# A change to a kernel

A Trainium2 kernel in raw Bass. Each change is traced through the code before it is run; then its result is given, and at the end why.

## The inputs

From the reference program:

~~~python
kernel_name = 'mk_conv_attn_hybrid_d4_conv_nchw384_r4_3f19fc'
~~~

The reference program's inputs, by name, type and shape:

~~~text
x: float32 [16, 96, 16, 16]
L0_conv_qkv_w: float32 [288, 96]
L0_conv_proj_w: float32 [96, 96]
L0_conv_proj_b: float32 [96]
L1_conv_Wq: float32 [96, 96]
L1_conv_Wk: float32 [96, 96]
L1_conv_Wv: float32 [96, 96]
L1_conv_head_w: float32 [6, 6]
L1_conv_gamma: float32 [6]
L1_conv_beta: float32 [6]
L1_conv_projW: float32 [96, 96]
L1_conv_projb: float32 [96]
L2_attn_w_attn: float32 [96, 288]
L2_attn_w_proj: float32 [96, 96]
L2_ffn_W1: float32 [384, 96]
L2_ffn_b1: float32 [384]
L2_ffn_W2: float32 [96, 384]
L2_ffn_b2: float32 [96]
L3_attn_qkv_w: float32 [288, 96]
L3_attn_qkv_b: float32 [288]
L3_attn_out_w: float32 [96, 96]
L3_attn_out_b: float32 [96]
L3_ffn_gate_w: float32 [96, 4]
L3_ffn_gate_b: float32 [4]
L3_ffn_w1: float32 [4, 96, 384]
L3_ffn_b1: float32 [4, 384]
L3_ffn_w2: float32 [4, 384, 96]
L3_ffn_b2: float32 [4, 96]
~~~

## The kernel

This version passes the check below. Parts that the changes do not touch are left out, as marked.

~~~python
import numpy as np
from contextlib import ExitStack
import concourse.bass as bass
from concourse import mybir
F32 = mybir.dt.float32
BF16 = mybir.dt.bfloat16
F32R = mybir.dt.float32r
ALU = mybir.AluOpType
ACT = mybir.ActivationFunctionType
AX = mybir.AxisListType
B, C, HH, WW = 16, 96, 16, 16
N = HH * WW
P = 128
NT = B * N // P
TPI = N // P
SB = 8
M = (HH // SB) * (WW // SB)
H0 = 8
NH, HD = 6, 16
QS = HD ** -0.5
HID = 4 * C
NJ = HID // P
NG = 5
GI = B // NG
GT = GI * N
NE = 4
QB = 128.0
QEPS = 1e-5
STK = 16 * 8
START = 1
TR0 = 3
NEG = -1e30
ONE = C
# ... lines 34 to 42 left out
def columns(parts):
    at, where = 0, {}
    for name, n in parts:
        where[name] = (at, at + n)
        at += n
    return where, at
NORM = {"gn0": 1, "gn1": 2, "lnf2": 3, "ln3": 4, "lnf3": 5}
# ... lines 50 to 52 left out
TURN = {"lnf2": 0, "ln3": 8, "lnf3": 16}
LOOP_ADDS = {"xb": B + 2, "q_ps": B + 2, "hi": B + 2, "lo": B + 2, "stacked0": STK * (B // 2 + 1), "stacked1": STK * (B // 2 + 1), "v_ps": B + 1, "v_sb": B + 1,
# ... lines 55 to 61 left out
def hybrid_kernel(nc, x_d, w96_d, w128_d, out_d):
    ctx = ExitStack()
    with ctx:
        def sb(name, shape, dt=F32):
            return ctx.enter_context(nc.sbuf_tensor(name, shape, dt))
        sems = {}
        def sg(name):
            if name not in sems:
                sems[name] = ctx.enter_context(nc.semaphore(name))
            return sems[name]
        def own(l, what):
            return sg(f"l1_{what}" if l == 1 else f"causal_{what}")
        def upto(l, what, count):
            return own(l, what), count + (LOOP_ADDS[what] if l == 3 else 0)
        mix_d = nc.dram_tensor("l1_mix", [B, NH, N, HD], F32, kind="Internal").ap()
        gate_d = nc.dram_tensor("moe_gate", [NE, NT * P], F32, kind="Internal").ap()
# ... lines 78 to 81 left out
        tok_all = sb("tok", [P, TPI + NT, C])
        tok = tok_all[:, TPI:, :]
# ... lines 84 to 92 left out
        chmv = sb("chmv", [P, NT, 2])
# ... lines 94 to 98 left out
        qk = sb("qk", [P, 2, NH // 2, 2, N], F32R)
        vh = sb("vh", [P, 2, TPI, NH, 2 * HD])
        nmax = sb("nmax", [P, 2, 2, TPI])
        orec = sb("orec", [P, B + 1, TPI, NH])
        ob = sb("ob", [P, TPI, C])
        oc = sb("oc", [P, N])
        ee = sb("ee", [P, 3, 2, TPI, N])
        ots = sb("ots", [P, 2, N])
        mixin = sb("mixin", [P, 2, TPI, C])
        mixt = sb("mixt", [P, N])
        w1hl = sb("w1hl", [P, 2, NE * HID], F32R)
        est = sb("est", [P, 2, TPI, NH, 6])
        esq = sb("esq", [P, TPI * NH, 2])
        ssq = sb("ssq", [P, 2, NH])
        var = sb("var", [P, 2, NH])
        half = sb("half", [P, NH])
        vsum = sb("vsum", [P, 2, C])
        sca = sb("sca", [P, 3, NH])
        lnr = sb("lnr", [P, 3, TPI])
        ps = ctx.enter_context(nc.psum_tensor("ps", [P, 8, 512], F32))
        def wa(name, rows=P):
            a, b = C96[name]
            return w96[0:rows, a:b]
        def wb(name, rows=P):
            a, b = C128[name]
            return w128[0:rows, a:b]
        ident = wb("ident")
        def last_dim(ap, n):
            return ap.unsqueeze(ap.ndim).broadcast_to(list(ap.shape) + [n])
        def mid_dim(ap, at, n):
            shape = list(ap.shape)
            return ap.unsqueeze(at).broadcast_to(shape[:at] + [n] + shape[at:])
        bd_w = 2 * M * B + M
        l0_xt = big[:, 0:NT * C].rearrange("p (t c) -> p t c", c=C)
# ... lines 133 to 149 left out
        NS = NE * NJ
        NB = B * N // 512
# ... lines 152 to 165 left out
        def scores_cols(l, qc):
            return N if l == 1 else P * (qc + 1)
        def blocks(l):
            return [(q, t) for t in range(TPI) for q in range(TPI) if l == 1 or t <= q]
        @block.sync
        def _(sp):
            half = B * N // 4
            for i in range(4):
                sp.dma_start(xc[:, i * half:(i + 1) * half], x_d[:, i * half:(i + 1) * half]).then_inc(sg(f"x_loaded{i}"), 16)
            sp.dma_start(w128[:, :], w128_d).then_inc(sg("w128_loaded"), 16)
            sp.dma_start(w96[:, :], w96_d).then_inc(sg("w96_loaded"), 16)
            flat = mix_d.rearrange("i g q d -> (i g q d)").rearrange("(t p c) -> p t c", p=P, c=C)
            for m in range(B):
                sp.wait_ge(sg("l1_out"), m + 1)
                for q in range(TPI):
                    sp.dma_start(mix_d[m, :, q * P:(q + 1) * P, :].rearrange("g q d -> q g d"),
                                 on1[:, q, m + 1, :].rearrange("p (g d) -> p g d", d=HD)).then_inc(sg("l1_stored"), 16)
                sp.wait_ge(sg("l1_stored"), 16 * TPI * (m + 1))
                if m >= 2:
# ... lines 185 to 188 left out
                def stack(n, par):
                    sp.wait_ge(*upto(l, "hi", n + 1))
                    for t, (hq, hk) in enumerate(((0, 0), (0, 1), (1, 0), (1, 1))):
                        if t == 1:
                            sp.wait_ge(*upto(l, "lo", n + 1))
                        parts = hl[:, par, :, :, :].rearrange("c a h x -> c (a h) x")[:, hq:hk + 3:hk + 2 - hq, :]
                        for hh in range(2):
                            r0 = hh * 4 * HD + t * HD
                            sp.dma_start(qk[r0:r0 + HD, par, :, :, :].bitcast(F32),
                                         parts[hh * (C // 2):(hh + 1) * (C // 2)].bitcast(F32)).then_inc(own(l, f"stacked{par}"), 16)
# ... lines 199 to 205 left out
            def load_gates(t):
                sp.dma_start(gates[:, t % 2], gate_d[:, t * 512:(t + 1) * 512].unsqueeze(0).broadcast_to([C, NE, 512])).then_inc(sg(f"moe_gates{t % 2}"), 16)
# ... lines 208 to 219 left out
        def _(pool):
            nc.gpsimd.memset(ones[:, :], 1.0).then_inc(sg("ones_set"), 1)
            nc.gpsimd.memset(l0_bd, 0.0).then_inc(sg("bd_zeroed"), 1)
            nc.gpsimd.memset(xn[:, B * N:], 1.0).then_inc(sg("pad_set"), 1)
            pool.wait_ge(sg("pad_set"), 1)
            pool.sem_inc(sg("zeroed"), START)
            for n, t in enumerate((qh[C:P], xn[C:P, 0:B * N], xb[C:P], kh[C:P], oc[C:P], vh[:, :, :, :, :], qk[:, :, :, :, :].bitcast(F32),
                      tok_all[:, 0:TPI, :], on_all[:, 0:TPI, :])):
                pool.wait_ge(sg("zeroed"), START + n)
                nc.gpsimd.memset(t, 0.0).then_inc(sg("zeroed"), 1)
            pool.wait_ge(sg("zeroed"), START + 9)
            for n, t in enumerate((xn[ONE:ONE + 1, :], xb[ONE:ONE + 1, :, :], oc[ONE:ONE + 1, :], vh[:, :, :, :, HD:HD + 1],
                                   mixt[C:P, :])):
                nc.gpsimd.memset(t, 1.0).then_inc(sg("ones_rows"), 1)
                pool.wait_ge(sg("ones_rows"), n + 1)
            nc.gpsimd.memset(half[:, :], -0.5).then_inc(sg("half_set"), 1)
            pool.wait_ge(sg("w128_loaded"), 16)
            nc.gpsimd.tensor_copy(identb[:, :], ident).then_inc(sg("bf_consts"), 1)
            nc.gpsimd.tensor_copy(maskb[:, :], wb("mask")).then_inc(sg("bf_consts"), 1)
            pool.wait_ge(sg("pad_set"), 1)
            def stage(l, n, par):
                pool.wait_ge(sg("pad_set"), 1)
                nc.gpsimd.tensor_copy(xb[0:C, par, :], xn[0:C, bass.ds(n * N, N)]).then_inc(own(l, "xb"), 1)
            def mix(l, n, par):
                pool.wait_ge(sg("l1_q_sb"), n + 1)
                for g in range(NH):
                    last = nc.gpsimd.tensor_tensor(qh[0:C, par, g, :], qs[:, :], wa("l1_hw", C)[:, g:g + 1].broadcast_to([C, N]), ALU.mult)
                last.then_inc(sg("l1_qmix"), 1)
            chain = [0]
            def link(ins):
                chain[0] += 1
                ins.then_inc(sg("pool_chain"), 1)
                pool.wait_ge(sg("pool_chain"), chain[0])
            def square_sums(m):
                pool.wait_ge(sg("l1_est"), TR0 + 3 * m + 3)
                pool.wait_ge(sg("l1_orec"), m + 2)
                if m >= 2:
                    pool.wait_ge(sg("l1_ssq_ps"), m - 1)
                e = est[:, m % 2].rearrange("p q h (s k) -> p (q h) s k", s=2)
                rec = orec[:, m + 1, :, :].rearrange("p q h -> p (q h)")
                link(nc.gpsimd.tensor_tensor(esq[:, :, :], e[:, :, :, 1], e[:, :, :, 1], ALU.mult))
                link(nc.gpsimd.tensor_scalar(esq[:, :, :], esq[:, :, :], float(N // 2), None, ALU.mult))
                link(nc.gpsimd.tensor_tensor(esq[:, :, :], esq[:, :, :], e[:, :, :, 2], ALU.add))
                link(nc.gpsimd.tensor_tensor(esq[:, :, 0], esq[:, :, 0], esq[:, :, 1], ALU.add))
                link(nc.gpsimd.tensor_tensor(esq[:, :, 0], esq[:, :, 0], rec, ALU.mult))
                link(nc.gpsimd.tensor_tensor(esq[:, :, 0], esq[:, :, 0], rec, ALU.mult))
                nc.gpsimd.tensor_tensor(ssq[:, m % 2, :], esq[:, 0:NH, 0], esq[:, NH:, 0], ALU.add).then_inc(sg("l1_ssq"), 1)
            def scale_outputs(m):
                pool.wait_ge(sg("l1_var"), m + 1)
                o = on1[:, :, m + 1, :].rearrange("p q (g d) -> p q g d", d=HD)
                rs, add, vo = sca[:, 0, :], sca[:, 1, :], vsum[:, m % 2, :].rearrange("p (g d) -> p g d", d=HD)
                link(nc.gpsimd.tensor_tensor(rs, var[:, m % 2, :], half[:, :], ALU.pow))
                link(nc.gpsimd.tensor_tensor(rs, rs, wb("l1_gamma"), ALU.mult))
                link(nc.gpsimd.tensor_scalar(add, rs, -1.0 / N, None, ALU.mult))
                link(nc.gpsimd.tensor_tensor(add, add, wb("l1_beta"), ALU.add))
                nc.gpsimd.tensor_tensor(o, o, mid_dim(last_dim(rs, HD), 1, TPI), ALU.mult)
                link(nc.gpsimd.tensor_tensor(vo, vo, last_dim(add, HD), ALU.mult))
                nc.gpsimd.tensor_tensor(o, o, mid_dim(vo, 1, TPI), ALU.add).then_inc(sg("l1_out"), 1)
            def inverse_deviation(m):
                pool.wait_ge(sg("l1_stats"), m + 1)
                if m >= 1:
                    pool.wait_ge(sg("l1_normed"), m)
                mean, v = (chmv[:, m * TPI:(m + 1) * TPI, a] for a in range(2))
                link(nc.gpsimd.tensor_scalar(lnr[:, 2, :], v, 1e-5, None, ALU.add))
                link(nc.gpsimd.tensor_tensor(lnr[:, 0, :], lnr[:, 2, :], half[:, 0:TPI], ALU.pow))
                link(nc.gpsimd.tensor_tensor(lnr[:, 1, :], mean, lnr[:, 0, :], ALU.mult))
                nc.gpsimd.tensor_scalar(lnr[:, 1, :], lnr[:, 1, :], -1.0, None, ALU.mult).then_inc(sg("l1_scale"), 1)
            for l in (1, 2, 3):
                pool.wait_ge(sg("w96_loaded"), 16)
                if l == 1:
                    pool.wait_ge(sg("l0_res"), 8)
                    nc.gpsimd.memset(et[:, 3:NH], 1.0).then_inc(sg("et_set"), 1)
                for n in range(2):
                    pool.wait_ge(sg(f"l{l}_xn"), (n + 1, B, 1)[l - 1])
                    stage(l, n, n)
                if l == 1:
                    for n in range(2):
                        mix(l, n, n)
                    pool.wait_ge(sg("l1_xn"), B)
                if l == 3:
                    nc.gpsimd.tensor_copy(w2hl[:, 0, :], wb("f3_w2")).then_inc(sg("f3_w2hi"), 1)
                    pool.wait_ge(sg("f3_w2hi"), 1)
                    nc.gpsimd.tensor_tensor(w2hl[:, 1, :], wb("f3_w2"), w2hl[:, 0, :].bitcast(F32), ALU.subtract).then_inc(sg("f3_w2lo"), 1)
                if l == 1:
                    pool.wait_ge(sg("half_set"), 1)
                    for i in range(B + 4):
                        if i < B:
                            pool.wait_ge(sg("l1_v_ps"), i + 1)
                            stage(l, i + 2, i % 2)
                        if i >= 4:
                            inverse_deviation(i - 4)
                        if 2 <= i < B + 2:
                            scale_outputs(i - 2)
                        if i < B:
                            pool.wait_ge(sg("l1_s_ps"), i * 3 + 3)
                            mix(l, i + 2, i % 2)
                        if 1 <= i < B + 1:
                            square_sums(i - 1)
                else:
                    with pool.Fori(0, B // 2) as it:
                        for par in range(2):
                            i = it * 2 + par
                            pool.wait_ge(*upto(l, "v_ps", i + 1))
                            stage(l, i + 2, par)
                if l == 1:
                    nc.gpsimd.tensor_copy(w1hl[:, 0, :], wa("f3_w1")).then_inc(sg("f3_whi"), 1)
                    pool.wait_ge(sg("f3_whi"), 1)
                    nc.gpsimd.tensor_tensor(w1hl[:, 1, :], wa("f3_w1"), w1hl[:, 0, :].bitcast(F32), ALU.subtract).then_inc(sg("f3_wlo"), 1)
                if l == 3:
                    pool.wait_ge(*upto(l, "et0", START + 3 * B))
                    pool.wait_ge(*upto(l, "et1", START + 3 * B))
                    pool.wait_ge(*upto(l, "added", B + 1 + START))
                if l == 2:
                    for step in F2_DVE:
                        if step[0] in "ay":
                            k, g = "ay".index(step[0]), int(step[1])
                            pool.wait_ge(sg(f"f2_amax{k}"), g + 1)
                            nc.gpsimd.partition_all_reduce(amax[:, 2 * k + 1, g:g + 1], amax[:, 2 * k, g:g + 1], P,
                                                           bass.bass_isa.ReduceOp.max).then_inc(sg(f"f2_gmax{k}"), 1)
            def add_expert(k):
                x = xc[:, (k // NE) * 512:(k // NE + 1) * 512]
                pool.wait_ge(sg("moe_gated"), k + 1)
                if k == 0:
                    pool.wait_ge(sg("xres"), 8)
                else:
                    pool.wait_ge(sg("moe_sum"), k)
                nc.gpsimd.tensor_tensor(x, ytmp[:, k % 2, :], x, ALU.add).then_inc(sg("moe_sum"), 1)
# ... lines 347 to 349 left out
        def _(act):
            for name in ["l1_et0", "l1_et1", "causal_et1"]:
                act.sem_inc(sg(name), START)
            def norm_sqrt(name, rows, cols):
                act.wait_ge(sg("norm_ve"), NORM[name])
                nc.scalar.activation(st[0:rows, 3, 0:cols], st[0:rows, 2, 0:cols], ACT.Sqrt).then_inc(sg("norm_sd"), 1)
            def norm_tail(name):
                norm_sqrt(name, P, NT)
                act.wait_ge(sg("norm_scale"), TURN[name] // 8 + 1)
                for g in range(9):
                    if g < 8:
                        t = 4 * g + 3
                        nc.scalar.activation(on[:, t, :], tok[:, t, :], ACT.Identity, bias=st[:, 6, t:t + 1],
                                             scale=st[:, 5, t:t + 1]).then_inc(sg("ln_ta"), 1)
                    if g >= 1:
                        act.wait_ge(sg("ln_t_ps"), TURN[name] + g)
                        nc.scalar.activation(xn[0:C, (g - 1) * 512:g * 512], ps[0:C, 4 + (g - 1) % 4, :], ACT.Copy).then_inc(sg("xn_copied"), 1)
# ... lines 367 to 371 left out
            act.wait_ge(sg("l0_dve"), L0_DVE["l0_logit"])
            nc.scalar.activation(aff[:, :, :], a0[:, :, :], ACT.Exp, scale=C ** -0.5).then_inc(sg("l0_act"), 1)
            nc.scalar.activation(st[:, 5, :], st[:, 4, :], ACT.Exp, scale=-C ** -0.5).then_inc(sg("l0_act"), 1)
            act.wait_ge(sg("l0_ps"), L0_PS["l0_qkv_ps"])
            nc.scalar.activation(qkv0[:, :, :], ps[0:C, 2, 0:3 * B * M].rearrange("p (a b) -> p a b", a=3), ACT.Copy).then_inc(sg("l0_act"), 1)
            act.wait_ge(sg("l0_dve"), L0_DVE["l0_sc"])
            nc.scalar.activation(pr2[:, :, :, :], pr[:, :, :, :], ACT.Exp, scale=(C // H0) ** -0.5).then_inc(sg("l0_act"), 1)
            act.wait_ge(sg("l0_ps"), L0_PS["l0_proj_ps"])
            nc.scalar.activation(s64[:, 5, :], ps[0:C, 0, 0:B * M], ACT.Identity, bias=wa("l0_pb", C)).then_inc(sg("l0_act"), 1)
            act.wait_ge(sg("l0_ps"), L0_PS["l0_stft_ps"])
            nc.scalar.activation(stft[:, :], ps[0:B * M, 1, 0:C], ACT.Copy).then_inc(sg("l0_act"), 1)
# ... lines 383 to 385 left out
            def copy_probs(l, k, h, hh):
                w = len(blocks(l)) * P
                act.wait_ge(*upto(l, "tr", TR0 + 2 * k + hh + 1))
                nc.scalar.activation(et[:, h, 0:w], ps[:, 4 + hh, 0:w], ACT.Copy).then_inc(own(l, f"et{hh}"), 1)
            def exps(l, k, kp, ke):
                act.wait_ge(*upto(l, "max", k + 1))
                if not isinstance(k, int) or k > 0:
                    act.wait_ge(*upto(l, "tr", TR0 + 2 * k - 4))
                    if l == 1:
                        act.wait_ge(sg("l1_est"), TR0 + k - 2)
                for hh in range(2):
                    for qc in range(TPI):
                        w = scores_cols(l, qc)
                        src = ps[:, 2 * kp + hh, qc * N:qc * N + w]
                        last = nc.scalar.activation(ee[:, ke, hh, qc, 0:w], src, ACT.Exp, bias=nmax[:, kp, hh, qc:qc + 1])
                    last.then_inc(own(l, "exp"), 1)
            def queries(l, n, par, m=0):
                act.wait_ge(*upto(l, "q_ps", n + 1))
                if l == 1:
                    if not isinstance(n, int) or n > 0:
                        act.wait_ge(sg("l1_qmix"), n)
                    nc.scalar.activation(qs[:, :], ps[0:C, 7, 0:N], ACT.Copy, scale=QS).then_inc(sg("l1_q_sb"), 1)
                    nc.scalar.activation(kh[0:C, par, :], ps[0:C, 7, N:2 * N], ACT.Copy).then_inc(sg("l1_k_sb"), 1)
                else:
                    if not isinstance(n, int) or l == 3:
                        act.wait_ge(*upto(l, f"stacked{par}", m * STK))
                    nc.scalar.activation(hl[:, par, :, 0, :], ps[0:C, 7, :].rearrange("p (a t) -> p a t", a=2), ACT.Copy).then_inc(own(l, "hi"), 1)
            def outputs_to_sbuf(l, i):
                act.wait_ge(*upto(l, "av", i + 2))
                nc.scalar.activation(ots[0:C, :, :], ps[0:C, 6, :].rearrange("p (a t) -> p a t", a=2), ACT.Copy).then_inc(own(l, "ot"), 1)
            def outputs_by_channel(l, i):
                act.wait_ge(*upto(l, "oc_ps", i + 2))
                nc.scalar.activation(oc[0:C, :], ps[0:C, 6, 0:N], ACT.Copy).then_inc(own(l, "oc"), 1)
            def mixed_tokens(i):
                m = i - 4
                if 0 <= m < B:
                    act.wait_ge(sg("l1_y_ps"), m + 1)
                    nc.scalar.activation(tok[:, m * TPI:(m + 1) * TPI, :], ps[:, 7, 0:TPI * C].rearrange("p (t c) -> p t c", c=C),
                                         ACT.Copy).then_inc(sg("l1_tok"), 1)
                m = i - 5
                if 0 <= m < B:
                    act.wait_ge(sg("l1_t_ps"), m + 1)
                    nc.scalar.activation(xn[0:C, m * N:(m + 1) * N], ps[0:C, 7, TPI * C:TPI * C + N], ACT.Copy).then_inc(sg("l2_xn"), 1)
            def normed_tokens(i):
                m = i - 4
                if 0 <= m < B:
                    act.wait_ge(sg("l1_scale"), m + 1)
                    act.wait_ge(sg("l1_tok"), m + 1)
                    if m >= 1:
                        act.wait_ge(sg("l1_t_ps"), m)
                    for t in range(TPI):
                        last = nc.scalar.activation(ob[:, t, :], tok[:, m * TPI + t, :], ACT.Identity, bias=lnr[:, 1, t:t + 1], scale=lnr[:, 0, t:t + 1])
                    last.then_inc(sg("l1_normed"), 1)
            for l in (1, 2, 3):
                if l == 1:
                    norm_sqrt("gn1", C, B)
                if l == 3:
                    norm_tail("ln3")
                    act.wait_ge(sg("xn_copied"), TURN["ln3"] + 8)
                    act.sem_inc(sg("l3_xn"), 1)
                queries(l, 0, 0)
                queries(l, 1, 1)
                exps(l, 0, 0, 0)
                def unit(j, k, i):
                    u, par = j % 3, j // 3
                    if l > 1 and u == 2:
                        outputs_by_channel(l, i - 1)
                    exps(l, k + 1, (j + 1) % 2, (u + 1) % 3)
                    if u == 0:
                        outputs_to_sbuf(l, i - 1)
                    if l == 1 and u == 0:
                        mixed_tokens(i)
                    if l == 1 and u == 1:
                        queries(l, i + 2, par)
                    if l > 1 and u == 0:
                        queries(l, i + 2, par, (k - j) // 6 + 1 if isinstance(k, int) else it + 1)
                    if l == 1 or u == 1:
                        copy_probs(l, k, 2 * u, 0)
                    if l == 1 or u != 0:
                        copy_probs(l, k, 2 * u + 1, 1)
                    if l == 1 and u == 1:
                        normed_tokens(i)
                if l == 1:
                    for i in range(B):
                        for u in range(3):
                            unit(i % 2 * 3 + u, 3 * i + u, i)
                else:
                    with act.Fori(0, B // 2) as it:
                        for j in range(6):
                            unit(j, it * 6 + j, it * 2 + j // 3)
                outputs_to_sbuf(l, B - 1)
                if l > 1:
                    outputs_by_channel(l, B - 1)
                if l == 1:
                    for i in range(B, B + 5):
                        mixed_tokens(i)
                        normed_tokens(i)
                if l == 2:
                    act.wait_ge(sg("f2_z"), 1)
                    for g in range(NG):
                        n = HID // NG
                        nc.scalar.activation(wa("f2_w1", C)[:, g * n:(g + 1) * n], wa("f2_w1", C)[:, g * n:(g + 1) * n], ACT.Sign,
                                             bias=s64[:, 1, g:g + 1]).then_inc(sg("f2_w1s"), 1)
                    for g in range(NG):
                        n = C // NG
                        v = wb("f2_w2").rearrange("p (j o) -> p j o", j=NJ)[:, :, g * n:(g + 1) * n]
                        nc.scalar.activation(v, v, ACT.Sign, bias=amax[:, 3, g:g + 1]).then_inc(sg("f2_w2s"), 1)
                    norm_tail("lnf2")
                    act.sem_inc(sg("f2_y1"), 6)
                    for step in F2_ACT:
                        g = int(step[1])
                        if step[0] == "c":
# ... lines 498 to 509 left out
            def split_high(t):
                if t >= 2:
                    act.wait_ge(sg("moe_h_ps"), NS * (t - 1))
                nc.scalar.activation(xhl[:, t % 2, 0, :], xn[:, t * 512:(t + 1) * 512], ACT.Copy).then_inc(sg("moe_xhi"), 1)
# ... lines 514 to 518 left out
            act.wait_ge(sg("f3_gl"), 1)
            nc.scalar.activation(gate[:, 1, :, :], gate[:, 0, :, :], ACT.Exp).then_inc(sg("f3_gexp"), 1)
            for n in range(NS * NB):
                act.wait_ge(sg("moe_h_ps"), n + 1)
# ... lines 523 to 531 left out
        def _(pe):
# ... lines 533 to 535 left out
            def group_sums(name):
                pe.wait_ge(sg("gn_mv"), NORM[name])
                mm(ps[0:C, 0, 0:B], wb("avg3", C), chmv[0:C, 0:B, 0], start=True, stop=True).then_inc(sg("gn_mg"), 1)
                pe.wait_ge(sg("gn_e"), NORM[name])
                mm(ps[0:C, 0, B:2 * B], wb("avg3", C), st[0:C, 1, 0:B], start=True, stop=True).then_inc(sg("gn_vg"), 1)
            def normed_to_channels(name, after=None):
                for g in range(8):
                    pe.wait_ge(sg("ln_tn"), TURN[name] + g + 1)
# ... lines 544 to 620 left out
            def project_qk(l, n, par):
                pe.wait_ge(*upto(l, "xb", n + 1))
                if not isinstance(n, int) or n >= 2:
                    pe.wait_ge(*upto(l, "v_sb", n - 1))
                    parts_ready(l, n - 1)
                mm(ps[0:C, 7, 0:N], wa(f"l{l}_q"), xb[:, par, :], start=True, stop=True)
                mm(ps[0:C, 7, N:2 * N], wa(f"l{l}_k"), xb[:, par, :], start=True, stop=True).then_inc(own(l, "q_ps"), 1)
            def parts_ready(l, n):
                for what in ("q_sb", "k_sb") if l == 1 else ("hi", "lo"):
                    if l == 1:
                        pe.wait_ge(sg(f"l1_{what}"), n + 1)
                    else:
                        pe.wait_ge(*upto(l, what, n + 1))
            def project_v(l, n, par):
                for t in range(TPI):
                    last = mm(ps[:, 7, t * C:(t + 1) * C], xb[:, par, t * P:(t + 1) * P], wa(f"l{l}_v"), start=True, stop=True)
                last.then_inc(own(l, "v_ps"), 1)
            def outputs(l, i):
                pe.wait_ge(*upto(l, "ot", i + 2))
                for q in range(TPI):
                    for g in range(2):
                        a = (q * 2 + g) * C
                        last = nc.tensor.transpose(ps[:, 6, a:a + C], ots[0:C, g, q * P:(q + 1) * P], wb("ident", C)[:, 0:C])
                last.then_inc(own(l, "oq"), 1)
            def outputs_back(l, i):
                pe.wait_ge(*upto(l, "on", i + 2))
                for q in range(TPI):
                    last = nc.tensor.transpose(ps[0:C, 6, q * P:(q + 1) * P], ob[:, q, :], ident)
                last.then_inc(own(l, "oc_ps"), 1)
            def project_outputs(l, i):
                pe.wait_ge(*upto(l, "oc", i + 2))
                for q in range(TPI):
                    last = mm(ps[:, 7, q * C:(q + 1) * C], oc[0:ONE + 1, q * P:(q + 1) * P], wa(f"l{l}_p", ONE + 1), start=True, stop=True)
                last.then_inc(own(l, "out_ps"), 1)
            def weigh_values(l, par, g):
                for tc in range(TPI):
                    q0 = 0 if l == 1 or tc == 0 else P
                    for r in range(3):
                        last = mm(ps[32 * r:32 * (r + 1), 6, g * N + q0:(g + 1) * N], vh[:, par, tc, 3 * g + r, :],
                                  et[:, 3 * g + r, tc * N:tc * N + N - q0], start=(tc == 0), stop=(tc == TPI - 1))
                return last
            def keys_ready(l, n, m, par):
                if l == 1:
                    pe.wait_ge(sg("l1_qmix"), n + 1)
                    pe.wait_ge(sg("l1_k_sb"), n + 1)
                else:
                    pe.wait_ge(*upto(l, f"stacked{par}", (m + 1) * STK))
            def output_sums(m, copied):
                if 0 <= m < B:
                    pe.wait_ge(sg("l1_ot"), copied)
                    pe.wait_ge(sg("l1_ssq"), m + 1)
                    pe.wait_ge(sg("l1_xsum"), 1)
                    mm(ps[:, 6, 4 * C:5 * C], xsr[:, m, :], wa("l1_v", C), start=True, stop=True)
                    mm(ps[:, 6, 5 * C:5 * C + NH], ones[:, :], ssq[:, m % 2, :], start=True, stop=True).then_inc(sg("l1_ssq_ps"), 1)
            def mixed_to_channels(m):
                if 0 <= m < B:
                    pe.wait_ge(sg("l1_mixed"), 16 * (m + 1))
                    for t in range(TPI):
                        last = nc.tensor.transpose(ps[0:C, 7, TPI * C + t * P:TPI * C + (t + 1) * P], mixin[:, m % 2, t, :], ident)
                    last.then_inc(sg("l1_mt_ps"), 1)
            def project_mixed(m):
                if 0 <= m < B:
                    pe.wait_ge(sg("l1_mt"), m + 1)
                    pe.wait_ge(sg("l1_v_sb"), min(m + 5, B + 1))
                    for t in range(TPI):
                        a = (m * TPI + t) * P
                        mm(ps[:, 7, t * C:(t + 1) * C], mixt[0:ONE + 1, t * P:(t + 1) * P], wa("l1_p", ONE + 1), start=True, stop=False)
                        last = mm(ps[:, 7, t * C:(t + 1) * C], xc[:, a:a + P], wb("ident", C)[:, 0:C], start=False, stop=True)
                    last.then_inc(sg("l1_y_ps"), 1)
            def normed_back(m):
                if 0 <= m < B:
                    pe.wait_ge(sg("l1_normed"), m + 1)
                    pe.wait_ge(sg("l1_v_sb"), min(m + 6, B + 1))
                    if m + 1 < B:
                        pe.wait_ge(sg("l1_mt"), m + 2)
                    for t in range(TPI):
                        last = nc.tensor.transpose(ps[0:C, 7, TPI * C + t * P:TPI * C + (t + 1) * P], ob[:, t, :], ident)
                    last.then_inc(sg("l1_t_ps"), 1)
            def bank_read(i):
                if i >= 4:
                    pe.wait_ge(sg("l1_tok"), i - 3)
                if i >= 5:
                    pe.wait_ge(sg("l2_xn"), i - 4)
            for l in (1, 2, 3):
# ... lines 705 to 724 left out
                def unit(j, k, i):
# ... lines 726 to 762 left out
                    if u == 2:
                        if l == 1:
# ... lines 765 to 767 left out
                            if i >= 2:
                                pe.wait_ge(sg("l1_var"), i - 1)
                        else:
                            pe.wait_ge(*upto(l, "oc", i + 1))
# ... lines 772 to 787 left out
                if l == 1:
# ... lines 789 to 797 left out
                    pe.wait_ge(sg("l2_xn"), B)
                    pe.wait_ge(sg("l1_var"), B)
                if l > 1:
                    outputs_back(l, B - 1)
                    pe.wait_ge(*upto(l, "v_sb", B + 1))
                    project_outputs(l, B - 1)
                pe.wait_ge(*upto(l, "max", 3 * B + 2))
                pe.wait_ge(*upto(l, "exp", 6 * B + 2))
                pe.wait_ge(*upto(l, "v_sb", B + 1))
# ... lines 807 to 845 left out
            def gate_logits(g):
                pe.wait_ge(sg("xn_copied"), TURN["lnf3"] + g + 1)
                for t in range(4 * g, 4 * g + 4):
                    last = mm(ps[:, 0, t * NE:(t + 1) * NE], xn[:, t * P:(t + 1) * P], wa("f3_gate"), start=True, stop=True)
                last.then_inc(sg("f3_gl_ps"), 1)
            pe.wait_ge(sg("xres"), 8)
            normed_to_channels("lnf3", gate_logits)
            def hidden(n):
                t, s = n // NS, n % NS
                if s == 0:
                    pe.wait_ge(sg("moe_x"), t + 1)
                if n >= 4:
                    pe.wait_ge(sg("moe_hi"), n - 3)
                for k, (w, x) in enumerate(((0, 0), (0, 1), (1, 0))):
                    last = mm(ps[:, 4 + n % 4, :], w1hl[:, w, s * P:(s + 1) * P], xhl[:, t % 2, x, :], start=(k == 0), stop=(k == 2))
                last.then_inc(sg("moe_h_ps"), 1)
            def expert_out(n):
                t, s = n // NS, n % NS
                e, j = s // NJ, s % NJ
                pe.wait_ge(sg("moe_hi"), n + 1)
                pe.wait_ge(sg("moe_lo"), n + 1)
                if j == 0 and t >= 1:
                    pe.wait_ge(sg("moe_gated"), NE * (t - 1) + e + 1)
                for k, (w, h) in enumerate(((0, 0), (1, 0), (0, 1))):
                    last = mm(ps[0:C, e, :], w2hl[:, w, s * C:(s + 1) * C], hhl[:, n % 4, h, :],
                              start=(j == 0 and k == 0), stop=(j == NJ - 1 and k == 2))
                last.then_inc(sg("moe_y"), 1)
            LAG = 3
# ... lines 874 to 886 left out
        def _(dve):
# ... lines 888 to 890 left out
            V = nc.vector
            chain = [0]
            def link(ins):
                chain[0] += 1
                ins.then_inc(sg("dve_chain"), 1)
                dve.wait_ge(sg("dve_chain"), chain[0])
            def group_norm(name):
# ... lines 898 to 909 left out
                link(V.tensor_tensor(st[0:C, 1, 0:B], st[0:C, 0, 0:B], st[0:C, 0, 0:B], ALU.mult))
                V.tensor_tensor(st[0:C, 1, 0:B], st[0:C, 1, 0:B], chmv[0:C, 0:B, 1], ALU.add).then_inc(sg("gn_e"), 1)
                dve.wait_ge(sg("gn_vg"), NORM[name])
                V.tensor_scalar(st[0:C, 2, 0:B], ps[0:C, 0, B:2 * B], 1e-5, None, ALU.add).then_inc(sg("norm_ve"), 1)
                dve.wait_ge(sg("norm_sd"), NORM[name])
                link(V.reciprocal(st[0:C, 5, 0:B], st[0:C, 3, 0:B]))
# ... lines 916 to 919 left out
            def token_stats(tiles):
                for t in tiles:
                    last = V.bn_stats(chst[:, t, :], tok[:, t, :])
                link(last)
                for t in tiles:
                    last = V.bn_aggr(chmv[:, t, :], chst[:, t, :])
                return last
            def layer_norm(name):
                if name != "ln3":
                    link(token_stats(range(NT)))
                V.tensor_scalar(st[:, 2, :], chmv[:, :, 1], 1e-5, None, ALU.add).then_inc(sg("norm_ve"), 1)
                dve.wait_ge(sg("norm_sd"), NORM[name])
                link(V.reciprocal(st[:, 5, :], st[:, 3, :]))
# ... lines 933 to 942 left out
            link(V.tensor_reduce(out=stf[:, :].rearrange("p (g w) -> p g w", w=WW // SB),
                                 in_=rowsum[:, :].rearrange("p (g h w) -> p g w h", h=SB, w=WW // SB), axis=AX.X, op=ALU.add))
            V.tensor_scalar(stf[:, :], stf[:, :], 1.0 / (SB * SB), None, ALU.mult).then_inc(sg("l0_dve"), 1)
            dve.wait_ge(sg("l0_ps"), L0_PS["l0_logit_ps"])
            lg = ps[:, 1, 0:NT * M].rearrange("p (t m) -> p t m", m=M)
            link(V.tensor_reduce(out=st[:, 4, :], in_=lg, axis=AX.X, op=ALU.max))
            link(V.tensor_scalar(st[:, 4, :], st[:, 4, :], 0.0, None, ALU.max))
            V.tensor_tensor(a0[:, :, :], lg, last_dim(st[:, 4, :], M), ALU.subtract).then_inc(sg("l0_dve"), 1)
            dve.wait_ge(sg("l0_act"), L0_ACT["l0_exp"])
            link(V.tensor_reduce(out=st[:, 6, :], in_=aff[:, :, :], axis=AX.X, op=ALU.add))
# ... lines 953 to 972 left out
            pr2_f = pr2[:, :, :, :].rearrange("p i m n -> p (i m) n")
            V.tensor_tensor(pr_f, sc, last_dim(s64[:, 3, :], M), ALU.subtract).then_inc(sg("l0_dve"), 1)
            dve.wait_ge(sg("l0_act"), L0_ACT["l0_sexp"])
            link(V.tensor_reduce(out=s64[:, 3, :], in_=pr2_f, axis=AX.X, op=ALU.add))
# ... lines 977 to 984 left out
            def maxima(l, k, kp):
                dve.wait_ge(*upto(l, "s_ps", k + 1))
                if l == 1:
                    src = ps[:, 2 * kp:2 * kp + 2, :].rearrange("p h (q t) -> p (h q) t", q=TPI)
                    last = V.tensor_reduce(out=nmax[:, kp, :, :].rearrange("p h q -> p (h q)"), in_=src, axis=AX.X, op=ALU.max, negate=True)
                else:
                    for qc in range(TPI):
                        last = V.tensor_reduce(out=nmax[:, kp, :, qc], in_=ps[:, 2 * kp:2 * kp + 2, qc * N:qc * N + scores_cols(l, qc)],
                                               axis=AX.X, op=ALU.max, negate=True)
                last.then_inc(own(l, "max"), 1)
            def keys(l, n, par, m=0):
                if l > 1:
                    dve.wait_ge(*upto(l, "hi", n + 1))
                    if not isinstance(n, int) or l == 3:
                        dve.wait_ge(*upto(l, f"stacked{par}", m * STK))
                    V.tensor_tensor(hl[:, par, :, 1, :], ps[0:C, 7, :].rearrange("p (a t) -> p a t", a=2), hl[:, par, :, 0, :].bitcast(F32), ALU.subtract).then_inc(own(l, "lo"), 1)
            def values(l, n, par):
                dve.wait_ge(*upto(l, "v_ps", n + 1))
                if not isinstance(n, int) or n > 0:
                    dve.wait_ge(*upto(l, "av", n))
                src = ps[:, 7, 0:TPI * C].rearrange("p (t h d) -> p t h d", t=TPI, d=HD)
                V.tensor_copy(vh[:, par, :, :, 0:HD], src).then_inc(own(l, "v_sb"), 1)
            def normalise_outputs(l, i):
                dve.wait_ge(*upto(l, "oq", i + 2))
                src = ps[:, 6, 0:4 * C].rearrange("p (q h d) -> p q h d", q=TPI, d=2 * HD)
                at = i + 1 if isinstance(i, int) else bass.ds(i + 1, 1)
                rec = orec[:, at, :, :] if isinstance(i, int) else orec[:, at, :, :].rearrange("p a q h -> p (a q) h")
                V.reciprocal(rec, src[:, :, :, HD]).then_inc(own(l, "orec"), 1)
                dve.wait_ge(*upto(l, "orec", i + 2))
                for q in range(TPI):
# ... lines 1015 to 1020 left out
            def add_outputs(l, i):
                dve.wait_ge(*upto(l, "out_ps", i + 2))
                tv = tok_all[:, bass.ds(i * TPI + TPI, TPI), :]
                V.tensor_tensor(tv, ps[:, 7, 0:TPI * C].rearrange("p (t c) -> p t c", c=C), tv, ALU.add).then_inc(own(l, "added"), 1)
            def variance(m):
                if 0 <= m < B:
                    dve.wait_ge(sg("l1_ssq_ps"), m + 1)
                    if m >= 2:
                        dve.wait_ge(sg("l1_out"), m - 1)
                    V.tensor_copy(vsum[:, m % 2, :], ps[:, 6, 4 * C:5 * C])
                    V.tensor_scalar(var[:, m % 2, :], ps[:, 6, 5 * C:5 * C + NH], 1.0 / (N * N), 1e-5 - 1.0 / (N * N),
                                    ALU.mult, ALU.add).then_inc(sg("l1_var"), 1)
            def mixed_copy(m):
                if 0 <= m < B:
                    dve.wait_ge(sg("l1_mt_ps"), m + 1)
                    if m >= 1:
                        dve.wait_ge(sg("l1_y_ps"), m)
                    V.tensor_copy(mixt[0:C, :], ps[0:C, 7, TPI * C:TPI * C + N]).then_inc(sg("l1_mt"), 1)
            def mixed_stats(m):
                if 0 <= m < B:
                    dve.wait_ge(sg("l1_tok"), m + 1)
                    token_stats(range(m * TPI, (m + 1) * TPI)).then_inc(sg("l1_stats"), 1)
            for l in (1, 2, 3):
                if l == 1:
# ... lines 1045 to 1062 left out
                    def copy_probs(hh):
                        w = len(blocks(l)) * P
                        dve.wait_ge(*upto(l, "tr", TR0 + 2 * k + hh + 1))
                        V.tensor_copy(et[:, 2 * u + hh, 0:w], ps[:, 4 + hh, 0:w]).then_inc(own(l, f"et{hh}"), 1)
# ... lines 1067 to 1124 left out
                    def quant_scale(k, g):
                        dve.wait_ge(sg(f"f2_gmax{k}"), g + 1)
                        m, q = amax[:, 2 * k + 1, g:g + 1], amax[:, 2 * k, g:g + 1]
                        link(V.tensor_scalar(m, m, QEPS, None, ALU.add))
                        link(V.reciprocal(q, m))
                        link(V.tensor_scalar(q, q, QB, None, ALU.mult))
# ... lines 1131 to 1194 left out
            def split_low(t):
                dve.wait_ge(sg("moe_xhi"), t + 1)
                V.tensor_tensor(xhl[:, t % 2, 1, :], xn[:, t * 512:(t + 1) * 512], xhl[:, t % 2, 0, :].bitcast(F32), ALU.subtract).then_inc(sg("moe_x"), 1)
            def gate_expert(k):
                t, e = k // NE, k % NE
                dve.wait_ge(sg("moe_y"), NJ * (k + 1))
                if e == 0:
                    dve.wait_ge(sg(f"moe_gates{t % 2}"), 16 * (t // 2 + 1))
                if k >= 2:
                    dve.wait_ge(sg("moe_sum"), k - 1)
                V.scalar_tensor_tensor(out=ytmp[:, k % 2, :], in0=ps[0:C, e, :], scalar=wa("f3_b2", C)[:, e:e + 1], in1=gates[:, t % 2, e, :],
                                       op0=ALU.add, op1=ALU.mult).then_inc(sg("moe_gated"), 1)
# ... lines 1207 to 1219 left out
def kernel(**inputs):
    from concourse import bacc
    from concourse.bass_utils import run_bass_kernel_spmd
    def get(name):
        return np.asarray(inputs[name])
    def with_bias(w, bias):
        return np.concatenate([w, bias.reshape(1, -1)])
# ... lines 1227 to 1229 left out
    def by_side(w):
        return w.reshape(-1, NH // 2, 2, HD).transpose(0, 2, 3, 1).reshape(-1, C)
# ... lines 1232 to 1244 left out
    def rows(v):
        return np.broadcast_to(v.reshape(1, -1), (P, v.size))
    def padded(m):
        out = np.zeros((P, m.shape[1]), m.dtype)
        out[:m.shape[0]] = m
        return out
# ... lines 1251 to 1267 left out
    args = [nc.dram_tensor(n, a.shape, mybir.dt.from_np(a.dtype), kind="ExternalInput").ap() for n, a in arrays.items()]
    out = nc.dram_tensor("out", [C, B * N], F32, kind="ExternalOutput").ap()
# ... lines 1270 to 1273 left out
~~~

## The check

Each version is built for the chip and then run in the instruction-level simulator with its race detector on. The run must end, and the outputs must be finite and agree with the reference within bounds. A version can fail by a data race, a semaphore race, a deadlock, NaN or inf, wrong values, a read of memory that it has not written, or a refusal by the build. The simulator fills memory that was never written with NaN and refuses most reads of bytes that still belong to an earlier tile.

## Change 1, to the kernel above

~~~diff
--- before.py
+++ after.py
@@ -111,10 +111,10 @@
         esq = sb("esq", [P, TPI * NH, 2])
         ssq = sb("ssq", [P, 2, NH])
         var = sb("var", [P, 2, NH])
-        half = sb("half", [P, NH])
+        eps = sb("eps", [P, 1])
         vsum = sb("vsum", [P, 2, C])
-        sca = sb("sca", [P, 3, NH])
-        lnr = sb("lnr", [P, 3, TPI])
+        sca = sb("sca", [P, 2, 2, NH])
+        lnr = sb("lnr", [P, TPI])
         ps = ctx.enter_context(nc.psum_tensor("ps", [P, 8, 512], F32))
         def wa(name, rows=P):
             a, b = C96[name]
@@ -232,7 +232,7 @@
                                    mixt[C:P, :])):
                 nc.gpsimd.memset(t, 1.0).then_inc(sg("ones_rows"), 1)
                 pool.wait_ge(sg("ones_rows"), n + 1)
-            nc.gpsimd.memset(half[:, :], -0.5).then_inc(sg("half_set"), 1)
+            nc.gpsimd.memset(eps[:, :], 1e-5).then_inc(sg("eps_set"), 1)
             pool.wait_ge(sg("w128_loaded"), 16)
             nc.gpsimd.tensor_copy(identb[:, :], ident).then_inc(sg("bf_consts"), 1)
             nc.gpsimd.tensor_copy(maskb[:, :], wb("mask")).then_inc(sg("bf_consts"), 1)
@@ -265,25 +265,23 @@
                 link(nc.gpsimd.tensor_tensor(esq[:, :, 0], esq[:, :, 0], rec, ALU.mult))
                 nc.gpsimd.tensor_tensor(ssq[:, m % 2, :], esq[:, 0:NH, 0], esq[:, NH:, 0], ALU.add).then_inc(sg("l1_ssq"), 1)
             def scale_outputs(m):
-                pool.wait_ge(sg("l1_var"), m + 1)
+                pool.wait_ge(sg("l1_rs"), m + 1)
                 o = on1[:, :, m + 1, :].rearrange("p q (g d) -> p q g d", d=HD)
-                rs, add, vo = sca[:, 0, :], sca[:, 1, :], vsum[:, m % 2, :].rearrange("p (g d) -> p g d", d=HD)
-                link(nc.gpsimd.tensor_tensor(rs, var[:, m % 2, :], half[:, :], ALU.pow))
+                rs, add, vo = sca[:, m % 2, 0, :], sca[:, m % 2, 1, :], vsum[:, m % 2, :].rearrange("p (g d) -> p g d", d=HD)
                 link(nc.gpsimd.tensor_tensor(rs, rs, wb("l1_gamma"), ALU.mult))
                 link(nc.gpsimd.tensor_scalar(add, rs, -1.0 / N, None, ALU.mult))
                 link(nc.gpsimd.tensor_tensor(add, add, wb("l1_beta"), ALU.add))
                 nc.gpsimd.tensor_tensor(o, o, mid_dim(last_dim(rs, HD), 1, TPI), ALU.mult)
                 link(nc.gpsimd.tensor_tensor(vo, vo, last_dim(add, HD), ALU.mult))
                 nc.gpsimd.tensor_tensor(o, o, mid_dim(vo, 1, TPI), ALU.add).then_inc(sg("l1_out"), 1)
-            def inverse_deviation(m):
-                pool.wait_ge(sg("l1_stats"), m + 1)
+            def normed_tokens(m):
+                pool.wait_ge(sg("l1_scale"), m + 1)
                 if m >= 1:
-                    pool.wait_ge(sg("l1_normed"), m)
-                mean, v = (chmv[:, m * TPI:(m + 1) * TPI, a] for a in range(2))
-                link(nc.gpsimd.tensor_scalar(lnr[:, 2, :], v, 1e-5, None, ALU.add))
-                link(nc.gpsimd.tensor_tensor(lnr[:, 0, :], lnr[:, 2, :], half[:, 0:TPI], ALU.pow))
-                link(nc.gpsimd.tensor_tensor(lnr[:, 1, :], mean, lnr[:, 0, :], ALU.mult))
-                nc.gpsimd.tensor_scalar(lnr[:, 1, :], lnr[:, 1, :], -1.0, None, ALU.mult).then_inc(sg("l1_scale"), 1)
+                    pool.wait_ge(sg("l1_t_ps"), m)
+                for t in range(TPI):
+                    last = nc.gpsimd.tensor_scalar(ob[:, t, :], tok[:, m * TPI + t, :], chmv[:, m * TPI + t, 0:1], lnr[:, t:t + 1],
+                                                   ALU.subtract, ALU.mult)
+                last.then_inc(sg("l1_normed"), 1)
             for l in (1, 2, 3):
                 pool.wait_ge(sg("w96_loaded"), 16)
                 if l == 1:
@@ -301,13 +299,12 @@
                     pool.wait_ge(sg("f3_w2hi"), 1)
                     nc.gpsimd.tensor_tensor(w2hl[:, 1, :], wb("f3_w2"), w2hl[:, 0, :].bitcast(F32), ALU.subtract).then_inc(sg("f3_w2lo"), 1)
                 if l == 1:
-                    pool.wait_ge(sg("half_set"), 1)
                     for i in range(B + 4):
                         if i < B:
                             pool.wait_ge(sg("l1_v_ps"), i + 1)
                             stage(l, i + 2, i % 2)
                         if i >= 4:
-                            inverse_deviation(i - 4)
+                            normed_tokens(i - 4)
                         if 2 <= i < B + 2:
                             scale_outputs(i - 2)
                         if i < B:
@@ -426,19 +423,31 @@
                 if 0 <= m < B:
                     act.wait_ge(sg("l1_t_ps"), m + 1)
                     nc.scalar.activation(xn[0:C, m * N:(m + 1) * N], ps[0:C, 7, TPI * C:TPI * C + N], ACT.Copy).then_inc(sg("l2_xn"), 1)
-            def normed_tokens(i):
+            logs = [0]
+            def inverse_deviation(i):
                 m = i - 4
                 if 0 <= m < B:
-                    act.wait_ge(sg("l1_scale"), m + 1)
-                    act.wait_ge(sg("l1_tok"), m + 1)
+                    act.wait_ge(sg("l1_stats"), m + 1)
                     if m >= 1:
-                        act.wait_ge(sg("l1_t_ps"), m)
-                    for t in range(TPI):
-                        last = nc.scalar.activation(ob[:, t, :], tok[:, m * TPI + t, :], ACT.Identity, bias=lnr[:, 1, t:t + 1], scale=lnr[:, 0, t:t + 1])
-                    last.then_inc(sg("l1_normed"), 1)
+                        act.wait_ge(sg("l1_normed"), m)
+                    nc.scalar.activation(lnr[:, :], chmv[:, m * TPI:(m + 1) * TPI, 1], ACT.Ln, bias=eps[:, :]).then_inc(sg("l1_logs"), 1)
+                    logs[0] += 1
+                    act.wait_ge(sg("l1_logs"), logs[0])
+                    nc.scalar.activation(lnr[:, :], lnr[:, :], ACT.Exp, scale=-0.5).then_inc(sg("l1_scale"), 1)
+            def inverse_root(i):
+                m = i - 2
+                if 0 <= m < B:
+                    act.wait_ge(sg("l1_var"), m + 1)
+                    rs = sca[:, m % 2, 0, :]
+                    nc.scalar.activation(rs, var[:, m % 2, :], ACT.Ln).then_inc(sg("l1_logs"), 1)
+                    logs[0] += 1
+                    act.wait_ge(sg("l1_logs"), logs[0])
+                    nc.scalar.activation(rs, rs, ACT.Exp, scale=-0.5).then_inc(sg("l1_rs"), 1)
             for l in (1, 2, 3):
                 if l == 1:
                     norm_sqrt("gn1", C, B)
+                    act.wait_ge(sg("eps_set"), 1)
+                    nc.scalar.preload_act_table_set("natural_log_exp_and_others")
                 if l == 3:
                     norm_tail("ln3")
                     act.wait_ge(sg("xn_copied"), TURN["ln3"] + 8)
@@ -457,6 +466,7 @@
                         mixed_tokens(i)
                     if l == 1 and u == 1:
                         queries(l, i + 2, par)
+                        inverse_deviation(i)
                     if l > 1 and u == 0:
                         queries(l, i + 2, par, (k - j) // 6 + 1 if isinstance(k, int) else it + 1)
                     if l == 1 or u == 1:
@@ -464,7 +474,7 @@
                     if l == 1 or u != 0:
                         copy_probs(l, k, 2 * u + 1, 1)
                     if l == 1 and u == 1:
-                        normed_tokens(i)
+                        inverse_root(i)
                 if l == 1:
                     for i in range(B):
                         for u in range(3):
@@ -479,7 +489,8 @@
                 if l == 1:
                     for i in range(B, B + 5):
                         mixed_tokens(i)
-                        normed_tokens(i)
+                        inverse_deviation(i)
+                        inverse_root(i)
                 if l == 2:
                     act.wait_ge(sg("f2_z"), 1)
                     for g in range(NG):
~~~

### Trace

1. Hunks in order.
 - Allocation: `half` [P,6] becomes `eps` [P,1], `sca` becomes [P,2,2,NH], `lnr` becomes [P,TPI].
 - Pool setup: `half_set` becomes `eps_set`, with value 1e-5.
 - `scale_outputs`: waits `l1_rs` instead of `l1_var`, loses the pow, uses slot m%2 of `sca`.
 - Pool `inverse_deviation` becomes `normed_tokens`, writing `ob` and incrementing `l1_normed`.
 - Pool loop: the call is swapped and the `half_set` wait goes.
 - ACT `normed_tokens` becomes `inverse_deviation` (Ln, Exp into `lnr`) and `inverse_root` (Ln, Exp into `sca`), with `l1_logs`, `l1_scale`, `l1_rs`.
 - ACT: waits `eps_set` and preloads a table set; calls go into unit u == 1 and into the tail.

2. Sizes. B = 16, N = 256, TPI = 2, NT = 32. Per partition `half` falls from 24 to 4 bytes, `sca` grows from 72 to 96, `lnr` falls from 24 to 8. Growth is nil, so space needs no sum. Two semaphore names are added net (`l1_logs`, `l1_rs`). The total of names cannot be formed from the printed lines.

3. Is `eps` written before ACT reads it? Pool's memset stands behind only its own `zeroed` and `ones_rows` waits, and `act.wait_ge(sg("eps_set"), 1)` precedes every Ln. Pool waits on nothing from ACT before it, so neither a hole nor a cycle appears.

4. Operands. `chmv[:, m*TPI:(m+1)*TPI, 1]` is [128,2] and matches `lnr[:, :]`; bias `eps` is [128,1]. On Pool, `chmv[..., 0:1]` and `lnr[:, t:t+1]` are both [128,1] F32 scalars, and nothing is in PSUM. The arithmetic is (tok − mean)·exp(−0.5·ln(v+1e-5)), equal to the former scale and bias. The table set named in the preload holds both exp and ln according to the Trainium skill, with copy as filler in every set. The skill says nothing of the method `preload_act_table_set`, so its existence is a residual uncertainty only.

5. Can Ln meet a non-positive value? `var` is ssq/65536 + 1e-5 − 1/65536. Each softmax row has sum of squares at least 1/256, so 256 rows give ssq of at least 1 per head, and var is at least about 1e-5 apart from rounding. Rounding of a ratio near 1.5e-5 is about 1e-12. The logarithm stays finite, and `var` is filled on all 128 partitions, because `ones` has 128 columns.

6. Same-engine chains on ACT. Ln increments `l1_logs`, `logs[0]` goes up, and ACT waits for that exact count before Exp reads the same bytes. Only ACT increments `l1_logs`, in program order: the first Ln is `inverse_root(2)` with count 1; at i = 4 `inverse_deviation` comes first, then `inverse_root`. No other increment can meet those waits.

7. `sca` reuse. ACT at m = 2 writes slot 0 while Pool may still use slot 0 of m = 0? ACT waits `l1_var` ≥ 3; DVE's `variance(2)` first waits `l1_out` ≥ 1, the last Pool instruction of `scale_outputs(0)`. That closes it for every m ≥ 2. For `var` and `vsum`, the same `l1_out` follows `l1_rs`, which follows ACT's Ln read of `var`. Pool's `vsum` read is now behind `l1_rs`, which is behind `l1_var`, whose instruction follows the `vsum` copy on DVE's FIFO.

8. `lnr` and `ob` reuse. ACT for m = 1 waits `l1_normed` ≥ 1, so Pool has read `lnr` of m = 0. Pool for m = 1 waits `l1_t_ps` ≥ 1 before rewriting `ob`, which PE reads in `normed_back(0)`. The increment is on t = 1 only; each Q7 core finishes its share of t = 0 before t = 1, and completion needs all eight cores. The dropped `l1_tok` wait survives: `l1_scale` follows `l1_stats`, which follows DVE's `l1_tok` wait. `chmv` of each m occupies its own tiles.

9. PSUM bank 7: `normed_back(m)` writes columns 192 to 447 after `l1_normed` ≥ m+1. Formerly that came from ACT after its bank 7 reads in the same iteration. Does the move lose this? `l1_scale` is incremented at i = m+4, u = 1, after `mixed_tokens(i)` and `queries(i + 2)` in ACT's strict FIFO, so the order carries through Pool. Only `copy_probs` has moved behind it, which reads banks 4 and 5, with its own `et0`/`et1` counts.

10. Deadlock, first trips. i = 2: ACT, at the end of u = 1, waits `l1_var` ≥ 1. That needs `l1_ssq_ps` 1, which needs Pool's `square_sums(0)` at Pool iteration 1. Pool iteration 1 needs `l1_s_ps` 6 and `l1_q_sb` 4 (ACT i = 1, u = 1), all earlier. PE itself demands `l1_var` ≥ i − 1 at u == 2 of the same i, so variance(0) is due by that point.

11. Deadlock, middle trip i = 8. ACT `inverse_deviation` m = 4 waits `l1_stats` 5 (after `l1_tok` 5, from ACT's u = 0) and `l1_normed` 4 (Pool iteration 7). Pool iteration 7 needs `l1_scale` 4 and `l1_rs` 6, both given by ACT at i = 7. Pool iteration 8 runs `stage(10)` before `normed_tokens(4)`, so `queries(10)`, which needs `xb`, is not held by the new wait; its `l1_qmix` 10 comes from Pool iteration 7. `inverse_root(8)` waits `l1_var` 7, whose `square_sums(6)` ends Pool iteration 7. Before, ACT already waited at u = 1 for a value derived from `l1_stats`; only u = 1's `copy_probs` now stands behind it. The places of `mixed_stats`, `variance` and `output_sums` in the DVE and PE units are left out, so this cannot be closed fully; no printed line makes a cycle.

12. Tail. ACT i = 16: `inverse_deviation` m = 12, `inverse_root` m = 14; Pool i = 16: `normed_tokens(12)`, `scale_outputs(14)`, then `square_sums(15)`. ACT i = 17: `l1_y_ps` 14 needs `l1_out` 14, already given from `l1_rs` 14 at ACT i = 15; then m = 13, and `inverse_root` m = 15 needs `l1_var` 16 from that `square_sums(15)`. ACT i = 19 gives `l1_scale` 16, and Pool's last trip, 19, gives `l1_normed` 16. ACT i = 20 makes only the last `l2_xn` copy. Counts match.

13. Weighing. No fault is established. The riskiest new access is ACT's write of `sca[m%2]` over Pool's in-place values, closed by `dve.wait_ge(sg("l1_out"), m - 1)` through `l1_var`. Residual risks are a hidden unit order making ACT's new `l1_var` or earlier `l1_stats` wait circular, and the preload call. The forecast is a pass.

Verdict before the run: it passes the check (chance of passing: 77 in 100).

### Result

The version passed the check.

## Why change 1 passed

A near version failed with a data race:

~~~text
RaceCondition: Single-core race (core 0)
READ(lnr) without proper synchronization with prior op WRITE(lnr) which is Activation instruction #459, but this READ is only synchronized with Activation instructions through #457.
Prior Instruction I-2134 : ACT Activation wait:S[l1_normed]>=14 out=[dt.float32@lnr_set:[[2, 128], [1, 2]]] in=[dt.float32@chmv_set+57:[[64, 128], [2, 2]], dt.float32@eps_set:[[1, 128], [1, 1]], 1, 0] func=ActivationFunctionType.Ln  update:S[l1_logs]++1
Current Instruction I-2136 : ACT Activation wait:S[l1_logs]>=30 out=[dt.float32@lnr_set:[[2, 128], [1, 2]]] in=[dt.float32@lnr_set:[[2, 128], [1, 2]], 0, -0.5, 0] func=ActivationFunctionType.Exp  update:S[l1_scale]++1
~~~

From that version to this one:

~~~diff
--- before.py
+++ after.py
@@ -424,4 +424,5 @@
                     act.wait_ge(sg("l1_t_ps"), m + 1)
                     nc.scalar.activation(xn[0:C, m * N:(m + 1) * N], ps[0:C, 7, TPI * C:TPI * C + N], ACT.Copy).then_inc(sg("l2_xn"), 1)
+            logs = [0]
             def inverse_deviation(i):
                 m = i - 4
@@ -431,5 +432,6 @@
                         act.wait_ge(sg("l1_normed"), m)
                     nc.scalar.activation(lnr[:, :], chmv[:, m * TPI:(m + 1) * TPI, 1], ACT.Ln, bias=eps[:, :]).then_inc(sg("l1_logs"), 1)
-                    act.wait_ge(sg("l1_logs"), 2 * m + 1 + min(2, B - 1 - m))
+                    logs[0] += 1
+                    act.wait_ge(sg("l1_logs"), logs[0])
                     nc.scalar.activation(lnr[:, :], lnr[:, :], ACT.Exp, scale=-0.5).then_inc(sg("l1_scale"), 1)
             def inverse_root(i):
@@ -439,5 +441,6 @@
                     rs = sca[:, m % 2, 0, :]
                     nc.scalar.activation(rs, var[:, m % 2, :], ACT.Ln).then_inc(sg("l1_logs"), 1)
-                    act.wait_ge(sg("l1_logs"), m + 1 + max(0, min(i - 3, B)))
+                    logs[0] += 1
+                    act.wait_ge(sg("l1_logs"), logs[0])
                     nc.scalar.activation(rs, rs, ACT.Exp, scale=-0.5).then_inc(sg("l1_rs"), 1)
             for l in (1, 2, 3):
~~~

The easiest place to break is the ACT pair in `inverse_deviation`: Exp reads the `lnr` that Ln has just written. ACT's issue order does not prove that write complete; the wait on `l1_logs` must include this Ln's own increment.

Roots run two trips ahead of deviations and stop at 16. At the Ln of deviation m, the true count is therefore min(m+2, 16) + m + 1: 3 for m = 0, 29 for 13, 31 for 14 and 32 for 15.

The near version waited for `2 * m + 1 + min(2, B - 1 - m)`. That gives 29 for m = 13, but 30 for m = 14 and 31 for m = 15, each one short. The message shows the first: Ln I-2134 waits `S[l1_normed]>=14`, so m = 14, and Exp I-2136 waits only `S[l1_logs]>=30`. The Ln of `inverse_root` m = 15 had already met that; the message holds the read synchronized only through #457, while the Ln of m = 14 is #459.

`logs[0] += 1` after each Ln, followed by `act.wait_ge(sg("l1_logs"), logs[0])`, makes every count exact, tail included. The deciding rule comes from the message: a read must be synchronized with the prior write, even on one engine. The Trainium skill reports a stale ScalarE accumulator output when no semaphore stands between. The near version on a chip is not run; harm is likely.

The trace in hindsight. Step 6 decided it: the wait takes "that exact count before Exp reads the same bytes", and its first counts, 1 and then deviation before root at i = 4, recount correctly.

Step 3 is false in "only its own `zeroed` and `ones_rows` waits": `pool.wait_ge(sg("pad_set"), 1)` also precedes the `eps` memset. Pool sets that semaphore itself, so the conclusion holds.

Step 11 rested on left-out placements in the PE and DVE units. The pass settles in the simulator the doubts of steps 4 and 13, the preload call and a circular wait. Step 13 called the `sca` write the riskiest; the near run failed on `lnr`.

To carry over. When two interleaved helpers on one engine share a counting semaphore, recount every wait at the last trips, where one helper stops first: each wait must count far enough to cover the instruction whose output is read next.
